# A change to a kernel

A Trainium2 kernel in Tile for eight cores. Each change is traced through the code before it is run; then its result is given, and at the end why.

## The inputs

From the reference program:

~~~python
kernel_name = 'mk_perceiver_d1_seqx_r2_ba9054'
~~~

The reference program's inputs, by name, type and shape, before any split over the cores:

~~~text
x: bfloat16 [64, 32, 512]
ctx_1024: bfloat16 [64, 257, 512]
mask_Bx1x1xS2_fk0: bfloat16 [64, 1, 1, 257]
L0_xattn_Wq: bfloat16 [512, 512]
L0_xattn_bq: bfloat16 [512]
L0_xattn_Wk: bfloat16 [512, 512]
L0_xattn_bk: bfloat16 [512]
L0_xattn_Wv: bfloat16 [512, 512]
L0_xattn_bv: bfloat16 [512]
L0_xattn_Wo: bfloat16 [512, 512]
L0_xattn_bo: bfloat16 [512]
L0_attn_in_proj_w: bfloat16 [512, 2048]
L0_attn_conv_w: bfloat16 [1024, 1, 4]
L0_attn_conv_b: bfloat16 [1024]
L0_attn_x_proj_w: bfloat16 [1024, 33]
L0_attn_dt_w: bfloat16 [1024]
L0_attn_dt_b: bfloat16 [1024]
L0_attn_A_log: bfloat16 [1024, 16]
L0_attn_D: bfloat16 [1024]
L0_attn_out_proj_w: bfloat16 [1024, 512]
L0_ffn_w1: bfloat16 [2048, 512]
L0_ffn_b1: bfloat16 [2048]
L0_ffn_w2: bfloat16 [512, 2048]
L0_ffn_b2: bfloat16 [512]
~~~

## The kernel

This version passes the check below. Parts that the changes do not touch are left out, as marked.

~~~python
import ml_dtypes
import numpy as np
import concourse.bass as bass
import concourse.tile as tile
from concourse import mybir
AF = mybir.ActivationFunctionType
OP = mybir.AluOpType
AX = mybir.AxisListType
BF = mybir.dt.bfloat16
F32 = mybir.dt.float32
PSUM = bass.MemoryType.PSUM
DRAM = bass.MemoryType.DRAM
R = 8
NB = 8
T = 32
D = 512
KEYS = 257
G = 4
E = 1024
N = 16
FT = 16
MAGIC = 12582912.0
# ... lines 23 to 33 left out
def _tables():
# ... lines 35 to 37 left out
    ident = np.eye(128)
# ... lines 39 to 43 left out
def kernel(tc, ins, outs):
    nc = tc.nc
    PE, V, S, P, SY = nc.tensor, nc.vector, nc.scalar, nc.gpsimd, nc.sync
# ... lines 47 to 52 left out
    dr = tc.tile_pool(name="dr", bufs=1, space=DRAM)
    with cst as c, dr as dp:
        ta = c.tile([128, 256], BF, name="ta")
        ident, bmask = ta[:, 0:128], ta[:, 128:256]
        identf = c.tile([128, 128], F32, name="identf")
        onesf = c.tile([128, 128], F32, name="onesf")
        onesb = c.tile([1, 128], BF, name="onesb")
        x_sb = c.tile([128, 2, D], BF, name="x_sb")
        x2 = c.tile([128, 2, D], F32, name="x2")
# ... lines 62 to 69 stand in the diff
        res = c.tile([128, 2, D], BF, name="res")
        resg0 = c.tile([128, R, D], BF, name="resg0")
        resg1 = c.tile([128, R, D], BF, name="resg1")
# ... lines 73 to 85 stand in the diff
        al = c.tile([128, 8, N], BF, name="al")
        V.memset(onesf[:], 1.0)
        V.memset(onesb[:], 1.0)
        V.memset(eps_t[:, 0:1], EPS_LN)
# ... lines 90 to 95 stand in the diff
            shared_outs=[wg[:], wsg[:], mxg[:], mxg2[:], resg0[:], resg1[:]],
            sems=5,
        ) as cc:
            sem_w, sem_m1, sem_m2, sem_r0, sem_r1 = cc.sems
            def layernorm(pool, src, stats, dst, ai):
                V.bn_stats(stats[:, 0:6], src)
                V.bn_aggr(stats[:, 6:8], stats[:, 0:6])
# ... lines 103 to 112 stand in the diff
                tc.tile_pool(name="as", bufs=2, space=PSUM) as p_s,
                tc.tile_pool(name="apv", bufs=1, space=PSUM) as p_pv,
            ):
                ctxl = at.tile([8, D], BF, name="ctxl")
                wmine = at.tile([128, 2048], BF, name="wmine")
                KTl = at.tile([128, G, NB], BF, name="KTl")
                ctxTl = at.tile([128, 4, NB], BF, name="ctxTl")
                wq = at.tile([128, 4, D], BF, name="wq", tag="e4")
                wk = at.tile([128, 4, D], BF, name="wk")
                wv = at.tile([128, 4, D], BF, name="wv")
                wo = at.tile([128, 4, D], BF, name="wo")
                bo = at.tile([1, D], BF, name="bo")
                bqkv = at.tile([12, 128], BF, name="bqkv")
                bT = at.tile([128, 12], F32, name="bT")
                Vl = at.tile([8, D], BF, name="Vl")
                Vlms = [at.tile([128, 2, G, 128], BF, name=f"Vlm{i}") for i in range(2)]
                Pls = [at.tile([128, 128], BF, name=f"Pl{i}") for i in range(2)]
                mk = at.tile([128, NB, KEYS], BF, name="mk")
                xn = at.tile([128, 2, D], BF, name="xn", tag="e2")
                xnT = at.tile([128, 4, 256], BF, name="xnT")
# ... lines 133 to 139 stand in the diff
                def load_ctx(b):
# ... lines 141 to 165 stand in the diff
                    SY.dma_start(out=dtb[:], in_=ins["L0_attn_dt_b"][:].partition_broadcast(128))
                    SY.dma_start(out=tb[:], in_=tab_b[:, :])
# ... lines 168 to 218 stand in the diff
                SY.dma_start(out=w2n[:], in_=ins["L0_ffn_w2"][:, :])
                def weights_quant():
                    V.tensor_reduce(ws[:, 0:2], w1n[:], AX.X, OP.max, apply_absolute_value=True)
                    V.tensor_reduce(ws[0:64, 2:3], w2n[:], AX.X, OP.max, apply_absolute_value=True)
# ... lines 223 to 228 stand in the diff
                        w1f = at.tile([128, D], F32, name="w1f", tag=f"wf2{j}")
                        P.tensor_scalar(w1f[:], w1n[:, j], ws[:, 6 + j:7 + j], MAGIC, OP.mult, OP.add)
                        P.tensor_scalar(w1i[:, j], w1f[:], -MAGIC, 1.0, OP.add, OP.mult)
                    p1 = p_mm.tile([128, 1024], BF, name="mm")
                    for j in range(2):
                        for k in range(4):
                            PE.transpose(p1[:, k * 256 + j * 128:k * 256 + j * 128 + 128],
                                         w1i[:, j, k * 128:(k + 1) * 128], ident)
                    V.tensor_scalar(wmine[:, 0:1024], p1[:], 127.0, -128.0, OP.min, OP.max)
                    w2i = at.tile([64, 2048], BF, name="w2i", tag="wi")
                    for j in range(4):
                        s = slice(512 * j, 512 * j + 512)
                        w2f = at.tile([64, 512], F32, name="w2f", tag=f"wf2{j % 2}")
                        P.tensor_scalar(w2f[:], w2n[:, s], ws[0:64, 8:9], MAGIC, OP.mult, OP.add)
                        P.tensor_scalar(w2i[:, s], w2f[:], -MAGIC, 1.0, OP.add, OP.mult)
                    p2 = p_mm.tile([128, 1024], BF, name="mm")
# ... lines 245 to 265 stand in the diff
                    for e in range(8):
                        PE.transpose(pt[:, e * 128:(e + 1) * 128], alr[:, e].rearrange("p b n -> p (b n)"), ident)
                    S.activation(Abc[:], pt[:], AF.Exp)
                ctxTs, KTs, VVs, st_b = {}, {}, {}, {}
                def ctx_t(b):
                    if b not in ctx:
                        load_ctx(b)
                    ctxTs[b] = aw.tile([128, 4, 256], BF, name="ctxT")
                    pc = p_tr.tile([128, 1024], BF, name="tr")
                    for k in range(4):
                        for j in range(2):
# ... lines 277 to 282 stand in the diff
                        pk = p_mm.tile([128, 512], F32, name="mm")
                        for g in (2 * gp, 2 * gp + 1):
                            for k in range(4):
                                PE.matmul(pk[:, (g % 2) * 256:(g % 2) * 256 + 256], wk[:, k, g * 128:(g + 1) * 128],
                                          ctxTs[b][:, k, :], start=(k == 0), stop=(k == 3))
# ... lines 288 to 294 stand in the diff
                def v_proj(b):
                    VV = VVs[b] = aw.tile([128, 2, D], BF, name="VV")
                    for j in range(2):
                        pv = p_mm.tile([128, 512], F32, name="mm")
                        for k in range(4):
                            PE.matmul(pv[:], ctxTs[b][:, k, j * 128:(j + 1) * 128], wv[:, k, :],
                                      start=(k == 0), stop=(k == 3))
                        S.activation(VV[:, j, :], pv[:], AF.Copy)
                def scores(b, gs):
# ... lines 304 to 309 left out
                    mkf, Pb, sm, _ = st_b[b]
# ... lines 311 to 326 left out
                    pt0 = p_tp.tile([128, 1024], BF, name="tp")
# ... lines 328 to 338 left out
                def pv_out(b):
                    PT, PTl = st_b[b]
                    po = p_pv.tile([128, G, 128], F32, name="pv")
                    for g in range(G):
                        for k in range(2):
                            PE.matmul(po[:, g, :], VVs[b][:, k, g * 128:(g + 1) * 128], PT[:, k, g, :],
                                      start=(k == 0), stop=False)
                        PE.matmul(po[:, g, :], Vlms[b // 2 % 2][:, b % 2, g, :], PTl[:], start=False, stop=True)
                    for h in range(4):
                        s = slice(32 * h, 32 * h + 32)
                        V.tensor_tensor(OT[s].rearrange("p g (t b) -> p g t b", b=NB)[:, :, :, b],
                                        po[s, :, 32 * h:32 * h + 32],
# ... lines 351 to 359 stand in the diff
                        if b:
                            pv_out(b - 1)
# ... lines 362 to 378 stand in the diff
                    for g in range(G):
                        PE.matmul(pp[:], OT[:, g, a * 128:(a + 1) * 128], wo[:, g, :],
# ... lines 381 to 389 stand in the diff
                uT = m.tile([128, 8, 24 + 256], BF, name="uT")
                xcT = m.tile([128, 8, 256], BF, name="xcT")
                zT = m.tile([128, 8, 256], BF, name="zT")
                zt = m.tile([128, 4, 128], BF, name="zt")
                bc_ = m.tile([128, 2, 33], F32, name="bc_")
# ... lines 395 to 400 left out
                dt = m.tile([128, 2, E], BF, name="dt")
                dtp = m.tile([128, 2, E], F32, name="dtp")
                dtx = m.tile([128, 2, E], BF, name="dtx")
                yvT = m.tile([128, 8, 256], BF, name="yvT")
                st = m.tile([128, 2, 8], F32, name="st")
                ph = tc.tile_pool(name="mps", bufs=2, space=PSUM)
# ... lines 407 to 412 stand in the diff
                        pt = bank("mm", BF)
                        for k in range(4):
                            PE.transpose(pt[:, k * 128:(k + 1) * 128], xn2[:, a, k * 128:(k + 1) * 128], ident)
                        V.tensor_copy(xnT2[:, :, sl[a]], pt[:, 0:512].rearrange("p (k t) -> p k t", k=4))
                    def proj(a, q, off, tag):
                        pu = bank(tag)
                        for e in range(4):
                            for k in range(4):
                                o = off + (4 * q + e) * 128
                                PE.matmul(pu[:, e * 128:(e + 1) * 128], win[:, k, o:o + 128], xnT2[:, k, sl[a]],
                                          start=(k == 0), stop=(k == 3))
                        return pu
                    def u_proj(a):
                        for q in range(2):
                            pu = proj(a, q, 0, f"h{q}")
                            o = uT[:, 4 * q:4 * q + 4, 24 + a * 128:152 + a * 128]
                            i = pu[:].rearrange("p (e t) -> p e t", e=4)
                            if q == 0:
# ... lines 431 to 462 stand in the diff
                        px = bank("h0" if a == 0 else "mm", BF)
                        for e in range(8):
                            PE.transpose(px[:, e * 128:(e + 1) * 128], xcT[:, e, sl[a]], ident)
                        V.tensor_tensor(dtx[:, a], dt[:, a], px[:], OP.mult)
                        V.tensor_tensor(b3(Cx[:, a]), b3(bmask), bc_[:, a, 16:32].unsqueeze(1).to_broadcast([128, NB, N]), OP.mult)
                        pct = bank("mm", BF)
                        PE.transpose(pct[:, 0:128], Cx[:, a], ident)
                        V.tensor_copy(Cm[:, a], pct[:, 0:128])
                        V.tensor_tensor(cbd[:, a, 0:16], bc_[:, a, 0:16], bc_[:, a, 16:32], OP.mult)
                        V.tensor_reduce(cbd[:, a, 16:17], cbd[:, a, 0:16], AX.X, OP.add)
                        V.tensor_scalar(dcb[:, a], ident, cbd[:, a, 16:17], None, OP.mult)
                    dAs = {}
                    def make_dA(t):
                        db = mw.tile([128, E], BF, name="db")
                        q0 = (t % 16) * NB
                        SY.dma_start(out=db[:], in_=dt[q0:q0 + NB, t // 16].unsqueeze(1).to_broadcast([NB, N, E]))
# ... lines 479 to 496 stand in the diff
                        a, tl = t // 16, t % 16
                        if t % 8 == 0:
                            py = bank("y")
                            toks = slice(t * 8, t * 8 + 64)
                            for e in range(8):
# ... lines 502 to 507 left out
                        for hf in range(2):
# ... lines 509 to 512 left out
                            if t < T - 1:
                                hh = bank(f"h{hf}")
                                PE.matmul(hh[:], Wd[:, a, tl * 128:(tl + 1) * 128], dtx[:, a, s], start=True, stop=(t == 0))
                                if t > 0:
                                    PE.matmul(hh[:], ident, g[:], start=False, stop=True)
                                h_prev[hf] = hh
                            if t > 0:
                                for e in range(4):
                                    o = (4 * hf + e) * 64 + (t % 8) * 8
# ... lines 522 to 530 stand in the diff
                        if tl == 15:
                            po = bank("mm")
                            for e in range(8):
# ... lines 534 to 568 stand in the diff
                                    OP.subtract, OP.mult)
                V.tensor_tensor(mxs[:, 4:5], mxs[:, 2:3], mxs[:, 3:4], OP.max)
                def global_max(src, gathered, sem, dst):
                    inc = cc.remote_dma_broadcast_einops(gathered[:], src, remote_sem=sem, repeat="R p f -> S p R f")
                    cc.wait_inc(sem, inc, acquire=[gathered[:]])
                    V.tensor_reduce(hm[:, FT:FT + 1], gathered[:, :, 0], AX.X, OP.max)
                    V.tensor_scalar(dgm[:], identf[:], hm[:, FT:FT + 1], None, OP.mult)
                    ps = p_sm.tile([128, 128], F32, name="sm")
                    PE.matmul(ps[:], onesf[:], dgm[:], start=True, stop=True)
                    V.tensor_reduce(hm[:, FT + 1:FT + 2], ps[:], AX.X, OP.max)
# ... lines 579 to 584 stand in the diff
                        S.activation(ln3[:, a], ln3[:, a], AF.Identity, bias=magic[:], scale=q[:, 1:2])
                    else:
                        V.tensor_scalar(ln3[:, a], ln3[:, a], q[:, 1:2], MAGIC, OP.mult, OP.add)
                    V.tensor_scalar(xi[:, a], ln3[:, a], MAGIC, MAGIC, OP.max, OP.subtract)
                    for k in range(4):
                        PE.transpose(px[:, a * 512 + k * 128:a * 512 + k * 128 + 128],
                                     xi[:, a, k * 128:(k + 1) * 128], ident)
# ... lines 592 to 602 stand in the diff
                    for j in range(2):
                        for k in range(4):
                            PE.matmul(pm[:, j * 256:(j + 1) * 256],
                                      wg[:, r, k * 256 + j * 128:k * 256 + j * 128 + 128], xiT[:, k, :],
                                      start=(k == 0), stop=(k == 3))
                    for j in range(2):
                        S.activation(u[:, 2 * r + j, :], pm[:, j * 256:(j + 1) * 256], AF.Relu,
                                     bias=b1[:, 3, 2 * r + j:2 * r + j + 1], scale=wsg[:, r, j:j + 1])
# ... lines 611 to 617 stand in the diff
                P.tensor_scalar(r8(sc2[:]), sw2, q[:, 2:3], 1.0, OP.mult, OP.mult)
                P.tensor_tensor(b2i[:], b2i[:], sc2[:], OP.mult)
                for a in range(2):
                    P.tensor_tensor(x3b[:, a], x3[:, a], b2i[:], OP.add)
                for i in range(8):
                    s = u[:, 2 * i:2 * i + 2, :]
                    if i % 2:
                        S.activation(s, s, AF.Identity, bias=magic[:], scale=q[:, 4:5])
                    else:
                        V.tensor_scalar(s, s, q[:, 4:5], MAGIC, OP.mult, OP.add)
                    V.tensor_scalar(hi[:, 2 * i:2 * i + 2, :], s, MAGIC + 255.0, MAGIC, OP.min, OP.subtract)
                for a in range(2):
                    pm = p_mm.tile([128, 512], F32, name="mm")
# ... lines 631 to 638 stand in the diff
        ov = out[:, :, :].rearrange("(r b) (a t) d -> a t b r d", r=R, a=2)
        for a, rg in ((0, resg0), (1, resg1)):
            for r in range(R):
                (SY if r % 2 else S).dma_start(out=ov[a, :, :, r], in_=rg[:, r])
~~~

## The check

Each version is built for the chip and then run in the instruction-level simulator with its race detector on. The run must end, and the outputs must be finite and agree with the reference within bounds. A version can fail by a data race, a semaphore race, a deadlock, NaN or inf, wrong values, a read of memory that it has not written, or a refusal by the build. The simulator fills memory that was never written with NaN and refuses most reads of bytes that still belong to an earlier tile. Tile gives a tile its slot at its first write; tiles of one tag take their slots in the order in which the code first writes them, while other ready work may be reordered; a deadlock over slots is found when the kernel is built.

## Change 1, to the kernel above

~~~diff
--- before.py
+++ after.py
@@ -62,8 +62,8 @@
         x3 = c.tile([128, 2, D], F32, name="x3")
         eps_t = c.tile([128, 2], F32, name="eps_t")
         wg = c.tile([128, R, 2048], BF, name="wg")
-        wsg = c.tile([128, R, 66], F32, name="wsg")
-        wsmine = c.tile([128, 66], F32, name="wsmine")
+        wsg = c.tile([128, R, 132], F32, name="wsg")
+        wsmine = c.tile([128, 132], F32, name="wsmine")
         mxs = c.tile([128, 8], F32, name="mxs")
         mxg = c.tile([128, R, 1], F32, name="mxg")
         mxg2 = c.tile([128, R, 1], F32, name="mxg2")
@@ -73,13 +73,17 @@
         win = c.tile([128, 4, 2 * E], BF, name="win")
         wout = c.tile([128, 8, D], BF, name="wout")
         wxp = c.tile([128, 8, 33], BF, name="wxp")
-        cw6 = c.tile([128, 8, 6], BF, name="cw6")
-        cbd8 = c.tile([16, 128], BF, name="cbd8")
+        cw6 = c.tile([128, 8, 6], F32, name="cw6")
+        cbd8 = c.tile([8, 768], BF, name="cbd8")
         cdiag = c.tile([128, 8, 6, 128], BF, name="cdiag")
-        onesw = c.tile([128, 128], BF, name="onesw")
+        onesw = c.tile([128, 512], BF, name="onesw")
         tb = c.tile([128, 2048], BF, name="tb")
         b1n = c.tile([16, 128], BF, name="b1n")
         b2 = c.tile([128, D], BF, name="b2")
+        b2r = c.tile([128, D], F32, name="b2r")
+        b1 = c.tile([128, 4, FT], F32, name="b1")
+        magic = c.tile([128, 1], F32, name="magic")
+        V.memset(magic[:], MAGIC)
         dtw = c.tile([128, E], BF, name="dtw")
         dtb = c.tile([128, E], BF, name="dtb")
         Abc = c.tile([128, E], BF, name="Abc")
@@ -90,6 +94,9 @@
         V.memset(eps_t[:, 1:2], -0.5)
         V.memset(onesw[:], 1.0)
         SY.dma_start(out=ta[:], in_=tab_a[:, :])
+        SY.dma_start(out=cbd8[:, 0:512], in_=ins["L0_attn_conv_w"][:, 0, :].rearrange("(k p) m -> k (p m)", p=128))
+        SY.dma_start(out=cbd8[:, 512:640], in_=ins["L0_attn_conv_b"][:].rearrange("(k p) -> k p", p=128))
+        SY.dma_start(out=cbd8[:, 640:768], in_=ins["L0_attn_D"][:].rearrange("(k p) -> k p", p=128))
         SY.dma_start(out=x_sb[:], in_=ins["x"][:, :, :].rearrange("b (a t) d -> t b a d", a=2))
         with tc.collective(
             replica_groups=groups,
@@ -103,10 +110,13 @@
                 P.tensor_tensor(stats[:, 7:8], stats[:, 7:8], eps_t[:, 0:1], OP.add)
                 P.tensor_tensor(stats[:, 7:8], stats[:, 7:8], eps_t[:, 1:2], OP.pow)
                 V.tensor_scalar(dst, src, stats[:, 6:7], stats[:, 7:8], OP.subtract, OP.mult)
+            def warm(tile_, n):
+                for _ in range(n):
+                    PE.matmul(tile_[:], onesw[:, 0:128], onesw[:], start=True, stop=True)
             with (
                 tc.tile_pool(name="att", bufs=1) as at,
                 tc.tile_pool(name="attw", bufs=2) as aw,
-                tc.tile_pool(name="attc", bufs=4) as ac,
+                tc.tile_pool(name="attc", bufs=3) as ac,
                 tc.tile_pool(name="atr", bufs=1, space=PSUM) as p_tr,
                 tc.tile_pool(name="atp", bufs=1, space=PSUM) as p_tp,
                 tc.tile_pool(name="amm", bufs=3, space=PSUM) as p_mm,
@@ -133,7 +143,7 @@
                 Qb = at.tile([128, NB, G, 4, T], BF, name="Qb")
                 OT = at.tile([128, G, 256], BF, name="OT")
                 ws = at.tile([128, 12], F32, name="ws")
-                dg = at.tile([64, 64], F32, name="dg")
+                dg = at.tile([64, 128], F32, name="dg")
                 w_in = lambda k: ins[k][:, :].rearrange("(k p) m -> p k m", p=128)
                 c_in = ins["ctx_1024"]
                 ctx = {}
@@ -141,25 +151,21 @@
                     ctx[b] = ac.tile([128, 2, D], BF, name="ctx")
                     SY.dma_start(
                         out=ctx[b][:], in_=c_in[b, 0:256, :].rearrange("(k p) d -> p k d", p=128))
-                load_ctx(0)
-                SY.dma_start(out=wk[:], in_=w_in("L0_xattn_Wk"))
-                load_ctx(1)
-                SY.dma_start(out=wv[:], in_=w_in("L0_xattn_Wv"))
                 for i, nm in enumerate(("bq", "bk", "bv")):
                     SY.dma_start(out=bqkv[4 * i:4 * i + 4, :],
                                  in_=ins["L0_xattn_" + nm][:].rearrange("(g p) -> g p", p=128))
+                load_ctx(0)
+                SY.dma_start(out=wk[:], in_=w_in("L0_xattn_Wk"))
+                SY.dma_start(out=wq[:], in_=w_in("L0_xattn_Wq"))
                 SY.dma_start(out=ctxl[:], in_=c_in[:, 256, :])
-                SY.dma_start(out=wq[:], in_=w_in("L0_xattn_Wq"))
+                load_ctx(1)
+                SY.dma_start(out=wv[:], in_=w_in("L0_xattn_Wv"))
                 SY.dma_start(out=mk[:], in_=ins["mask_Bx1x1xS2_fk0"][:, 0, 0, :].partition_broadcast(128))
                 load_ctx(2)
-                load_ctx(3)
-                SY.dma_start(out=cw6[:, :, 0:4], in_=ins["L0_attn_conv_w"][:, 0, :].rearrange("(k p) m -> p k m", p=128))
-                SY.dma_start(out=cbd8[0:8, :], in_=ins["L0_attn_conv_b"][:].rearrange("(k p) -> k p", p=128))
-                SY.dma_start(out=cbd8[8:16, :], in_=ins["L0_attn_D"][:].rearrange("(k p) -> k p", p=128))
                 SY.dma_start(out=al[:], in_=ins["L0_attn_A_log"][:, :].rearrange("(k p) m -> p k m", p=128))
-                SY.dma_start(out=wo[:], in_=w_in("L0_xattn_Wo"))
-                SY.dma_start(out=bo[:], in_=ins["L0_xattn_bo"][None, :])
                 def late_loads():
+                    SY.dma_start(out=wo[:], in_=w_in("L0_xattn_Wo"))
+                    SY.dma_start(out=bo[:], in_=ins["L0_xattn_bo"][None, :])
                     SY.dma_start(out=win[:], in_=ins["L0_attn_in_proj_w"][:, :].rearrange("(k p) m -> p k m", p=128))
                     SY.dma_start(out=wxp[:], in_=ins["L0_attn_x_proj_w"][:, :].rearrange("(k p) m -> p k m", p=128))
                     SY.dma_start(out=dtw[:], in_=ins["L0_attn_dt_w"][:].partition_broadcast(128))
@@ -168,51 +174,60 @@
                     SY.dma_start(out=b1n[:], in_=ins["L0_ffn_b1"][:].rearrange("(f p) -> f p", p=128))
                     SY.dma_start(out=b2[:], in_=ins["L0_ffn_b2"][:].partition_broadcast(128))
                     SY.dma_start(out=wout[:], in_=ins["L0_attn_out_proj_w"][:, :].rearrange("(k p) m -> p k m", p=128))
-                P.memset(Qb[:], 0.0)
-                for v_ in Vlms + Pls:
-                    P.memset(v_[:], 0.0)
+                V.memset(Qb[:], 0.0)
                 V.tensor_copy(identf[:], ident)
-                ptb = p_tr.tile([128, 1024], BF, name="tr")
-                PE.transpose(ptb[:, 0:12], bqkv[:], ident[0:12, 0:12])
-                V.tensor_copy(bT[:], ptb[:, 0:12])
                 st = at.tile([128, 2, 8], F32, name="st")
                 for a in range(2):
                     layernorm(at, x_sb[:, a], st[:, a], xn[:, a], a)
-                pt = p_tr.tile([128, 1024], BF, name="tr")
-                for a in range(2):
+                for v_ in Vlms + Pls:
+                    P.memset(v_[:], 0.0)
+                ptb = p_tp.tile([128, 1024], BF, name="tp")
+                PE.transpose(ptb[:, 0:12], bqkv[:], ident[0:12, 0:12])
+                for k in range(6):
+                    src = cbd8[:, k:512:4] if k < 4 else cbd8[:, 128 * k:128 * k + 128]
+                    PE.transpose(ptb[:, 16 + 8 * k:24 + 8 * k], src, ident[0:8, 0:8])
+                V.tensor_copy(bT[:], ptb[:, 0:12])
+                V.tensor_copy(cw6[:], ptb[:, 16:64].rearrange("p (k e) -> p e k", k=6))
+                V.tensor_scalar(bT[:, 0:4], bT[:, 0:4], float(1.0 / np.sqrt(32.0)), None, OP.mult)
+                warm(p_s.tile([128, 512], F32, name="s"), 10)
+                def q_proj():
+                    pt = p_tp.tile([128, 1024], BF, name="tp")
+                    for a in range(2):
+                        for k in range(4):
+                            PE.transpose(pt[:, k * 256 + a * 128:k * 256 + a * 128 + 128],
+                                         xn[:, a, k * 128:(k + 1) * 128], ident)
+                    V.tensor_copy(xnT[:].rearrange("p k t -> p (k t)"), pt[:])
+                    for gp in range(2):
+                        pq = p_mm.tile([128, 512], F32, name="mm")
+                        for g in (2 * gp, 2 * gp + 1):
+                            for k in range(4):
+                                PE.matmul(pq[:, (g % 2) * 256:(g % 2) * 256 + 256], wq[:, k, g * 128:(g + 1) * 128],
+                                          xnT[:, k, :], start=(k == 0), stop=(k == 3))
+                        for g in (2 * gp, 2 * gp + 1):
+                            for h in range(4):
+                                s = slice(32 * h, 32 * h + 32)
+                                o = Qb[s, :, g, h, :]
+                                i = pq[s, (g % 2) * 256:(g % 2) * 256 + 256].rearrange("p (t b) -> p b t", b=NB)
+                                if h % 2:
+                                    V.tensor_scalar(o, i, float(1.0 / np.sqrt(32.0)), bT[s, g:g + 1], OP.mult, OP.add)
+                                else:
+                                    S.activation(o, i, AF.Identity, bias=bT[s, g:g + 1], scale=float(1.0 / np.sqrt(32.0)))
+                def leftover():
+                    pl = p_tp.tile([128, 1024], BF, name="tp")
                     for k in range(4):
-                        PE.transpose(pt[:, k * 256 + a * 128:k * 256 + a * 128 + 128],
-                                     xn[:, a, k * 128:(k + 1) * 128], ident)
-                V.tensor_copy(xnT[:].rearrange("p k t -> p (k t)"), pt[:])
-                V.tensor_scalar(bT[:, 0:4], bT[:, 0:4], float(1.0 / np.sqrt(32.0)), None, OP.mult)
-                for g in range(G):
-                    pq = p_mm.tile([128, 512], F32, name="mm")
+                        PE.transpose(pl[:, k * 8:k * 8 + 8], ctxl[:, k * 128:(k + 1) * 128], ident[0:8, 0:8])
+                    V.tensor_copy(ctxTl[:].rearrange("p k b -> p (k b)"), pl[:, 0:32])
+                    pk = p_mm.tile([128, 512], F32, name="mm")
+                    for g in range(G):
+                        for k in range(4):
+                            PE.matmul(pk[:, g * 8:g * 8 + 8], wk[:, k, g * 128:(g + 1) * 128], ctxTl[:, k, :],
+                                      start=(k == 0), stop=(k == 3))
+                    V.tensor_tensor(KTl[:], pk[:, 0:32].rearrange("p (g b) -> p g b", g=G),
+                                    bT[:, 4:8].unsqueeze(2).to_broadcast([128, G, NB]), OP.add)
+                    pv = p_mm.tile([128, 512], F32, name="mm")
                     for k in range(4):
-                        PE.matmul(pq[:, 0:256], wq[:, k, g * 128:(g + 1) * 128], xnT[:, k, :],
-                                  start=(k == 0), stop=(k == 3))
-                    for h in range(4):
-                        s = slice(32 * h, 32 * h + 32)
-                        o = Qb[s, :, g, h, :]
-                        i = pq[s, 0:256].rearrange("p (t b) -> p b t", b=NB)
-                        if h % 2:
-                            V.tensor_scalar(o, i, float(1.0 / np.sqrt(32.0)), bT[s, g:g + 1], OP.mult, OP.add)
-                        else:
-                            S.activation(o, i, AF.Identity, bias=bT[s, g:g + 1], scale=float(1.0 / np.sqrt(32.0)))
-                pl = p_tr.tile([128, 1024], BF, name="tr")
-                for k in range(4):
-                    PE.transpose(pl[:, k * 8:k * 8 + 8], ctxl[:, k * 128:(k + 1) * 128], ident[0:8, 0:8])
-                V.tensor_copy(ctxTl[:].rearrange("p k b -> p (k b)"), pl[:, 0:32])
-                pk = p_mm.tile([128, 512], F32, name="mm")
-                for g in range(G):
-                    for k in range(4):
-                        PE.matmul(pk[:, g * 8:g * 8 + 8], wk[:, k, g * 128:(g + 1) * 128], ctxTl[:, k, :],
-                                  start=(k == 0), stop=(k == 3))
-                V.tensor_tensor(KTl[:], pk[:, 0:32].rearrange("p (g b) -> p g b", g=G),
-                                bT[:, 4:8].unsqueeze(2).to_broadcast([128, G, NB]), OP.add)
-                pv = p_mm.tile([128, 512], F32, name="mm")
-                for k in range(4):
-                    PE.matmul(pv[0:8, :], ctxTl[:, k, :], wv[:, k, :], start=(k == 0), stop=(k == 3))
-                V.tensor_copy(Vl[:], pv[0:8, :])
+                        PE.matmul(pv[0:8, :], ctxTl[:, k, :], wv[:, k, :], start=(k == 0), stop=(k == 3))
+                    V.tensor_copy(Vl[:], pv[0:8, :])
                 w1n = at.tile([128, 2, D], BF, name="w1n", tag="e2")
                 w2n = at.tile([64, 2048], BF, name="w2n", tag="e4")
                 SY.dma_start(out=w1n[:], in_=ins["L0_ffn_w1"][:, :].rearrange("(j p) d -> p j d", p=128))
@@ -223,6 +238,7 @@
                     V.memset(ws[64:128, 2:3], 1.0)
                     V.tensor_scalar(ws[:, 3:6], ws[:, 0:3], EPS_Q, float(1.0 / 127.0), OP.max, OP.mult)
                     V.reciprocal(ws[:, 6:9], ws[:, 3:6])
+                    V.tensor_copy(wsmine[:, 2:4], ws[:, 6:8])
                     V.tensor_copy(wsmine[:, 0:2], ws[:, 3:5])
                     w1i = at.tile([128, 2, D], BF, name="w1i", tag="wi")
                     for j in range(2):
@@ -245,21 +261,15 @@
                     for f in range(FT):
                         PE.transpose(p2[:, f * 64:(f + 1) * 64], w2i[:, f * 128:(f + 1) * 128], ident[0:64, 0:64])
                     V.tensor_scalar(wmine[:, 1024:2048], p2[:], 127.0, -128.0, OP.min, OP.max)
-                    V.tensor_scalar(dg[:], identf[0:64, 0:64], ws[0:64, 5:6], None, OP.mult)
+                    V.tensor_scalar(dg[:, 0:64], identf[0:64, 0:64], ws[0:64, 5:6], None, OP.mult)
+                    V.tensor_scalar(dg[:, 64:128], identf[0:64, 0:64], ws[0:64, 8:9], None, OP.mult)
                     p3 = p_mm.tile([128, 512], F32, name="mm")
-                    PE.matmul(p3[:, 0:64], onesf[0:64, :], dg[:], start=True, stop=True)
-                    V.tensor_copy(wsmine[:, 2:66], p3[:, 0:64])
+                    PE.matmul(p3[:, 0:128], onesf[0:64, :], dg[:], start=True, stop=True)
+                    V.tensor_copy(wsmine[:, 4:132], p3[:, 0:128])
                     inc = cc.remote_dma_broadcast_einops(wg[:], wmine[:], remote_sem=sem_w, repeat="R p f -> S p R f")
                     inc += cc.remote_dma_broadcast_einops(wsg[:], wsmine[:], remote_sem=sem_w, repeat="R p f -> S p R f")
                     cc.wait_inc(sem_w, inc, acquire=[wg[:], wsg[:]])
                 def mamba_params():
-                    pt = p_mm.tile([128, 1024], BF, name="mm")
-                    PE.transpose(pt[:, 0:16], cbd8[:], ident[0:16, 0:16])
-                    V.tensor_copy(cw6[:, :, 4], pt[:, 0:8])
-                    V.tensor_copy(cw6[:, :, 5], pt[:, 8:16])
-                    for e in range(8):
-                        V.tensor_tensor(cdiag[:, e], ident.unsqueeze(1).to_broadcast([128, 6, 128]),
-                                        cw6[:, e, :].unsqueeze(2).to_broadcast([128, 6, 128]), OP.mult)
                     alr = at.tile([128, 8, NB, N], BF, name="alr")
                     P.tensor_copy(alr[:], al[:].unsqueeze(2).to_broadcast([128, 8, NB, N]))
                     pt = p_mm.tile([128, 1024], BF, name="mm")
@@ -277,6 +287,8 @@
                             PE.transpose(pc[:, k * 256 + j * 128:k * 256 + j * 128 + 128],
                                          ctx[b][:, j, k * 128:(k + 1) * 128], ident)
                     V.tensor_copy(ctxTs[b][:].rearrange("p k t -> p (k t)"), pc[:])
+                    if 3 <= b + 2 < NB:
+                        load_ctx(b + 2)
                 def k_proj(b):
                     KT = KTs[b] = aw.tile([128, G, KEYS], BF, name="KT")
                     for gp in range(2):
@@ -288,7 +300,8 @@
                         for g in (2 * gp, 2 * gp + 1):
                             S.activation(KT[:, g, 0:256], pk[:, (g % 2) * 256:(g % 2) * 256 + 256],
                                          AF.Identity, bias=bT[:, 4 + g:5 + g])
-                    P.tensor_copy(KT[:, :, 256], KTl[:, :, b])
+                def left_kv(b):
+                    P.tensor_copy(KTs[b][:, :, 256], KTl[:, :, b])
                     if b % 2 == 0:
                         for g in range(G):
                             SY.dma_start(out=Vlms[b // 2 % 2][g:g + 1, :, g, :], in_=Vl[b:b + 2, g * 128:(g + 1) * 128])
@@ -351,9 +364,16 @@
                                         bT[s, 8:12].unsqueeze(2).to_broadcast([32, G, T]), OP.add)
                 ctx_t(0)
                 k_proj(0)
+                q_proj()
+                leftover()
+                left_kv(0)
+                ctx_t(1)
                 v_proj(0)
-                ctx_t(1)
                 late_loads()
+                with tc.high_priority(-400):
+                    for e in range(8):
+                        for k in range(6):
+                            V.tensor_scalar(cdiag[:, e, k], ident, cw6[:, e, k:k + 1], None, OP.mult)
                 with tc.manual_schedule(engines={mybir.EngineType.PE}):
                     for b in range(NB):
                         scores(b, (0, 1))
@@ -362,17 +382,22 @@
                         scores(b, (2, 3))
                         if b + 1 < NB:
                             k_proj(b + 1)
+                            left_kv(b + 1)
                             v_proj(b + 1)
+                        if b == 2:
+                            with tc.high_priority(-600):
+                                mamba_params()
                         if b == 4:
                             with tc.high_priority(-600):
                                 weights_quant()
-                        if b == 5:
-                            with tc.high_priority(-600):
-                                mamba_params()
+                        if b == NB - 1:
+                            warm(p_mm.tile([128, 512], F32, name="mm"), 6)
                         p_trans(b)
                         if b + 2 < NB:
                             ctx_t(b + 2)
+                    warm(p_mm.tile([128, 512], F32, name="mm"), 4)
                     pv_out(NB - 1)
+                    warm(p_mm.tile([128, 512], F32, name="mm"), 4)
                 for a in range(2):
                     pp = p_mm.tile([128, 512], F32, name="mm")
                     PE.matmul(pp[:], onesb[:], bo[:], start=True, stop=False)
@@ -381,9 +406,9 @@
                                   start=False, stop=(g == 3))
                     V.tensor_tensor(x2[:, a], pp[:], x_sb[:, a], OP.add)
             with (
-                tc.tile_pool(name="mam", bufs=1) as m,
-                tc.tile_pool(name="mdA", bufs=4) as mw,
-                tc.tile_pool(name="mg", bufs=2) as mg,
+                tc.tile_pool(name="mam", bufs=1, reuse_waits="tile") as m,
+                tc.tile_pool(name="mdA", bufs=4, reuse_waits="tile") as mw,
+                tc.tile_pool(name="mg", bufs=2, reuse_waits="tile") as mg,
             ):
                 xn2 = m.tile([128, 2, D], BF, name="xn2")
                 xnT2 = m.tile([128, 4, 256], BF, name="xnT2")
@@ -407,6 +432,13 @@
                 with ph as pp:
                     bank = lambda tag, dt_=F32: pp.tile([128, 512 if dt_ == F32 else 1024], dt_, name=f"ps_{tag}", tag=tag)
                     P.memset(uT[:, :, 0:24], 0.0)
+                    P.tensor_tensor(b2r[:].rearrange("p (r d) -> p r d", r=R), b2[:].rearrange("p (r d) -> p r d", r=R),
+                                    wsg[:, :, 68:132], OP.mult)
+                    pb = pp.tile([128, 1024], BF, name="ps_mm", tag="mm")
+                    PE.transpose(pb[:, 0:16], b1n[:], ident[0:16, 0:16])
+                    V.tensor_copy(b1[:, 0, :], pb[:, 0:16])
+                    b1f = lambda i: b1[:, i, :].rearrange("p (r j) -> p r j", j=2)
+                    P.tensor_tensor(b1f(2), b1f(0), wsg[:, :, 2:4], OP.mult)
                     sl = [slice(0, 128), slice(128, 256)]
                     def norm_in(a):
                         layernorm(m, x2[:, a], st[:, a], xn2[:, a], a)
@@ -431,32 +463,29 @@
                                 V.tensor_copy(o, i)
                             else:
                                 S.activation(o, i, AF.Copy)
-                    def conv(a):
-                        for q in range(2):
-                            pc = bank("y")
-                            for e4 in range(4):
-                                e = 4 * q + e4
-                                for k in range(4):
-                                    PE.matmul(pc[:, e4 * 128:(e4 + 1) * 128], cdiag[:, e, k, :],
-                                              uT[:, e, a * 128 + k * 8:a * 128 + k * 8 + 128], start=(k == 0), stop=False)
-                                PE.matmul(pc[:, e4 * 128:(e4 + 1) * 128], cdiag[:, e, 4, :], onesw[:],
-                                          start=False, stop=True)
-                            S.activation(xcT[:, 4 * q:4 * q + 4, sl[a]], pc[:].rearrange("p (e t) -> p e t", e=4), AF.Silu)
-                    def z_proj(a):
-                        for q in range(2):
-                            pz = proj(a, q, E, "mm")
-                            S.activation(zt[:], pz[:].rearrange("p (e t) -> p e t", e=4), AF.Tanh, scale=0.5)
-                            V.scalar_tensor_tensor(zT[:, 4 * q:4 * q + 4, sl[a]], zt[:], 1.0,
-                                                   pz[:].rearrange("p (e t) -> p e t", e=4), OP.add, OP.mult)
+                    def conv(a, q):
+                        pc = bank("y")
+                        for e4 in range(4):
+                            e = 4 * q + e4
+                            for k in range(4):
+                                PE.matmul(pc[:, e4 * 128:(e4 + 1) * 128], cdiag[:, e, k, :],
+                                          uT[:, e, a * 128 + k * 8:a * 128 + k * 8 + 128], start=(k == 0), stop=False)
+                            PE.matmul(pc[:, e4 * 128:(e4 + 1) * 128], cdiag[:, e, 4, :], onesw[:, 0:128],
+                                      start=False, stop=True)
+                        S.activation(xcT[:, 4 * q:4 * q + 4, sl[a]], pc[:].rearrange("p (e t) -> p e t", e=4), AF.Silu)
+                    def z_proj(a, q):
+                        pz = proj(a, q, E, "mm")
+                        S.activation(zt[:], pz[:].rearrange("p (e t) -> p e t", e=4), AF.Tanh, scale=0.5)
+                        V.scalar_tensor_tensor(zT[:, 4 * q:4 * q + 4, sl[a]], zt[:], 1.0,
+                                               pz[:].rearrange("p (e t) -> p e t", e=4), OP.add, OP.mult)
                     def x_proj(a):
                         px = bank("mm")
                         for e in range(8):
                             PE.matmul(px[:, 0:33], xcT[:, e, sl[a]], wxp[:, e, :], start=(e == 0), stop=(e == 7))
                         V.tensor_copy(bc_[:, a, :], px[:, 0:33])
                         V.scalar_tensor_tensor(dtp[:, a], dtw[:], bc_[:, a, 32:33], dtb[:], OP.mult, OP.add)
-                        S.activation(dt[:, a], dtp[:, a], AF.Softplus)
+                    b3 = lambda ap: ap.rearrange("p (b n) -> p b n", b=NB)
                     def operators(a):
-                        b3 = lambda ap: ap.rearrange("p (b n) -> p b n", b=NB)
                         V.tensor_tensor(b3(Bx[:, a]), b3(bmask), bc_[:, a, 0:16].unsqueeze(1).to_broadcast([128, NB, N]), OP.mult)
                         V.tensor_tensor(Wd[:, a].rearrange("p (t m) -> p t m", t=16), tb[:].rearrange("p (t m) -> p t m", t=16),
                                         Bx[:, a].unsqueeze(1).to_broadcast([128, 16, 128]), OP.mult)
@@ -479,18 +508,26 @@
                         (V if t % 3 == 1 else P).tensor_tensor(db[:], db[:], Abc[:], OP.mult)
                         dAs[t] = mw.tile([128, E], BF, name="da")
                         S.activation(dAs[t][:], db[:], AF.Exp, scale=-1.0)
-                    norm_in(0)
-                    norm_in(1)
-                    u_proj(0)
-                    u_proj(1)
-                    conv(0)
-                    x_proj(0)
-                    conv(1)
-                    operators(0)
                     AHEAD = 3
-                    for t in range(1, 1 + AHEAD):
-                        make_dA(t)
-                    x_proj(1)
+                    with tc.manual_schedule(engines={mybir.EngineType.PE, mybir.EngineType.Activation}):
+                        warm(bank("y"), 6)
+                        norm_in(0)
+                        norm_in(1)
+                        u_proj(0)
+                        u_proj(1)
+                        conv(0, 0)
+                        conv(0, 1)
+                        conv(1, 0)
+                        x_proj(0)
+                        conv(1, 1)
+                        x_proj(1)
+                        S.activation(dt[:, 0], dtp[:, 0], AF.Softplus)
+                        S.activation(dt[:, 1], dtp[:, 1], AF.Softplus)
+                        operators(0)
+                        z_proj(0, 0)
+                        z_proj(0, 1)
+                        for t in range(1, 1 + AHEAD):
+                            make_dA(t)
                     h_prev = [None, None]
                     py = None
                     for t in range(T):
@@ -522,9 +559,9 @@
                                     PE.matmul(py[:, o:o + 8], g[:, e * 128:(e + 1) * 128], Cm[:, a, tl * 8:tl * 8 + 8],
                                               start=False, stop=(t % 8 == 7 and hf == 1 and e == 3))
                         if t == 1:
-                            z_proj(0)
                             operators(1)
-                            z_proj(1)
+                            z_proj(1, 0)
+                            z_proj(1, 1)
                         if t % 8 == 7:
                             V.scalar_tensor_tensor(yvT[:, :, toks], py[:].rearrange("p (e t) -> p e t", e=8), 0.5,
                                                    zT[:, :, toks], OP.mult, OP.mult)
@@ -534,35 +571,30 @@
                                 PE.matmul(po[:], yvT[:, e, sl[a]], wout[:, e, :], start=(e == 0), stop=(e == 7))
                             V.tensor_tensor_reduce(x3[:, a], po[:], x2[:, a], 1.0, -3.0e38, OP.add, OP.max, mxs[:, a:a + 1])
             with (
-                tc.tile_pool(name="ffn", bufs=1) as f_,
+                tc.tile_pool(name="ffn", bufs=1, reuse_waits="tile") as f_,
                 tc.tile_pool(name="ftr", bufs=1, space=PSUM) as p_tr,
                 tc.tile_pool(name="fsm", bufs=1, space=PSUM) as p_sm,
                 tc.tile_pool(name="fmm", bufs=3, space=PSUM) as p_mm,
+                tc.tile_pool(name="fw", bufs=1, space=PSUM) as p_w,
+                tc.manual_schedule(engines={mybir.EngineType.PE}),
             ):
                 ln3 = f_.tile([128, 2, D], F32, name="ln3")
                 xi = f_.tile([128, 2, D], BF, name="xi")
                 xiT = f_.tile([128, 4, 256], BF, name="xiT")
                 u = f_.tile([128, FT, 256], F32, name="u")
                 hi = f_.tile([128, FT, 256], BF, name="hi")
-                b1 = f_.tile([128, 4, FT], F32, name="b1")
                 b2i = f_.tile([128, D], F32, name="b2i")
                 sc2 = f_.tile([128, D], F32, name="sc2")
                 x3b = f_.tile([128, 2, D], F32, name="x3b")
-                b2r = f_.tile([128, D], F32, name="b2r")
                 dgm = f_.tile([128, 128], F32, name="dgm")
                 q = f_.tile([128, 8], F32, name="q")
                 hm = f_.tile([128, FT + 2], F32, name="hm")
-                magic = f_.tile([128, 1], F32, name="magic")
-                V.memset(magic[:], MAGIC)
-                pb = p_tr.tile([128, 1024], BF, name="tr")
-                PE.transpose(pb[:, 0:16], b1n[:], ident[0:16, 0:16])
-                V.tensor_copy(b1[:, 0, :], pb[:, 0:16])
                 sw1 = wsg[:, :, 0:2]
-                sw2 = wsg[:, :, 2:66]
+                sw2 = wsg[:, :, 4:68]
                 r8 = lambda ap: ap.rearrange("p (r d) -> p r d", r=R)
-                V.reciprocal(r8(b2r[:]), sw2)
-                P.tensor_tensor(b2r[:], b2r[:], b2[:], OP.mult)
                 st = f_.tile([128, 2, 8], F32, name="st")
+                scratch = p_w.tile([128, 512], F32, name="w")
+                warm(scratch, 16)
                 for a in range(2):
                     layernorm(f_, x3[:, a], st[:, a], ln3[:, a], a)
                     V.tensor_scalar(mxs[:, 2 + a:3 + a], mxs[:, a:a + 1], st[:, a, 6:7], st[:, a, 7:8],
@@ -579,6 +611,7 @@
                     V.tensor_scalar(dst[:, 0:1], hm[:, FT + 1:FT + 2], EPS_Q, float(1.0 / 255.0), OP.max, OP.mult)
                     V.reciprocal(dst[:, 1:2], dst[:, 0:1])
                 global_max(mxs[:, 4:5], mxg, sem_m1, q[:, 0:2])
+                warm(scratch, 8)
                 px = p_tr.tile([128, 1024], BF, name="tr")
                 for a in range(2):
                     if a:
@@ -592,11 +625,8 @@
                     V.tensor_scalar(xiT[:, :, a * 128:(a + 1) * 128],
                                     px[:, a * 512:(a + 1) * 512].rearrange("p (k t) -> p k t", k=4),
                                     255.0, None, OP.min)
-                b1f = lambda i: b1[:, i, :].rearrange("p (r j) -> p r j", j=2)
-                V.tensor_scalar(b1f(1), sw1, q[:, 0:1], None, OP.mult)
-                V.reciprocal(b1[:, 2, :], b1[:, 1, :])
-                V.tensor_tensor(b1[:, 1, :], b1[:, 0, :], b1[:, 2, :], OP.mult)
-                V.tensor_scalar(b1[:, 1, :], b1[:, 1, :], MAGIC, MAGIC, OP.add, OP.subtract)
+                V.tensor_scalar(b1[:, 1, :], b1[:, 2, :], q[:, 1:2], MAGIC, OP.mult, OP.add)
+                V.tensor_scalar(b1[:, 1, :], b1[:, 1, :], -MAGIC, None, OP.add)
                 V.tensor_tensor(b1f(3), b1f(1), sw1, OP.mult)
                 for r in range(R):
                     pm = p_mm.tile([128, 512], F32, name="mm")
@@ -611,7 +641,9 @@
                     V.tensor_reduce(hm[:, 2 * r:2 * r + 2], u[:, 2 * r:2 * r + 2, :], AX.X, OP.max)
                 V.tensor_reduce(mxs[:, 5:6], hm[:, 0:FT], AX.X, OP.max)
                 V.tensor_tensor(mxs[:, 5:6], mxs[:, 5:6], q[:, 0:1], OP.mult)
+                warm(scratch, 8)
                 global_max(mxs[:, 5:6], mxg2, sem_m2, q[:, 2:4])
+                warm(scratch, 8)
                 V.tensor_tensor(q[:, 4:5], q[:, 0:1], q[:, 3:4], OP.mult)
                 V.tensor_scalar(b2i[:], b2r[:], q[:, 3:4], MAGIC, OP.mult, OP.add)
                 P.tensor_scalar(b2i[:], b2i[:], -MAGIC, 1.0, OP.add, OP.mult)
@@ -631,8 +663,11 @@
                     for f in range(FT):
                         PE.matmul(pm[:], hi[:, f, a * 128:(a + 1) * 128], wg[:, :, 1024 + f * 64:1024 + (f + 1) * 64],
                                   start=(f == 0), stop=(f == FT - 1))
-                    V.tensor_tensor(ln3[:, a], pm[:], sc2[:], OP.mult)
-                    V.tensor_tensor(res[:, a], ln3[:, a], x3b[:, a], OP.add)
+                    hs = (slice(0, 256), slice(256, 512))
+                    for s in hs:
+                        V.tensor_tensor(ln3[:, a, s], pm[:, s], sc2[:, s], OP.mult)
+                    for s in hs:
+                        V.tensor_tensor(res[:, a, s], ln3[:, a, s], x3b[:, a, s], OP.add)
                     rg, sm_ = (resg0, sem_r0) if a == 0 else (resg1, sem_r1)
                     inc = cc.remote_dma_broadcast_einops(rg[:], res[:, a], remote_sem=sm_, repeat="R p f -> S p R f")
                     cc.wait_inc(sm_, inc, acquire=[rg[:]])
~~~

### Trace

1. Diff in order.
 - Constants: `wsg`/`wsmine` 66→132 columns; `cw6` F32; `cbd8` [8,768]; `onesw` 512 wide; `b2r`, `b1`, `magic` move into pool `c`.
 - Loads: three early `cbd8` DMAs; `warm` added; `attc` 4→3; load order changed; `wo`/`bo` go to `late_loads`.
 - Attention prologue: bias and conv transposes in `tp`; `q_proj`, `leftover`, `left_kv` become functions.
 - `weights_quant` also sends reciprocals; `mamba_params` loses `cdiag` and moves to b==2.
 - Mamba: `reuse_waits="tile"`, early `b2r` and `b1[:,2]`, conv and z split by q, manual PE and Activation order.
 - FFN: manual PE, bank `w`, reciprocals taken from `wsg`, halved epilogue.

2. Who writes `wsmine`? `ws[:, 3:6]` are scales and `ws[:, 6:9]` reciprocals. Columns 0:2 come from `ws[:, 3:5]`, 2:4 from `ws[:, 6:8]`, 4:132 from `p3[:, 0:128]`. `dg[:, 0:64]` holds `ws[0:64, 5:6]` on the diagonal, `dg[:, 64:128]` holds `ws[0:64, 8:9]`. So 4:68 is the w2 scale and 68:132 its reciprocal. 2+2+128 = 132, no hole. Readers: `sw1` 0:2, the Relu's `scale=wsg[:, r, j:j + 1]` 0:2, `sw2` 4:68, `b1f(2)` 2:4, `b2r` 68:132. All agree.

3. Does the bias arithmetic still match? Old: round(b1 / (sw1·q0)). New: `b1f(2)` = b1·(1/sw1), then times `q[:, 1:2]` (the reciprocal of q0) plus MAGIC, stored in F32, then `-MAGIC`. It is the same quantity up to a last-bit difference, with the rounding still in the F32 store. `b2r` = b2·(1/sw2), as before. Shapes: `b2` as r=8, d=64 against `wsg[:, :, 68:132]` [128,8,64]; `b1f` r=8, j=2 against [128,8,2].

4. Is `wsg` read before it arrives? The new P reads come after `cc.wait_inc(sem_w, inc, acquire=[wg[:], wsg[:]])` in code, and the acquire names `wsg`. Each core's `sem_w` sends precede that wait, and neither of them needs the later P read, so no cross-core cycle forms.

5. Does `cbd8` hold what the transposes expect? Row k holds 128·4 contiguous weights, p·4+m. `cbd8[:, k:512:4]` for k=0 takes 0,4,…,508: 128 elements; for k=3, 3,…,511. For k=4 and 5 the ranges are 512:640 and 640:768. Outputs go to `ptb` columns 16+8k, the last 56:64. The copy `"p (k e) -> p e k"` fills all of `cw6` [128,8,6]. The Trainium skill's PSUM page says a 2-byte transpose writes pairs as whole words and clears the bank's bits but not its data; counts 12 and 8 are even, starts 0,16,…,56 are 4-byte aligned, so nothing is lost. `cw6` in F32 serves as the scalar for all 48 `cdiag` writes, before `conv` reads them.

6. Ctx slots, three buffers. Loads 0,1,2 fill them. `ctx_t(0)` loads nothing since b+2 = 2. `ctx_t(1)` loads 3 into the slot of ctx 0, whose readers were `ctx_t(0)`'s transposes. `ctx_t(2)` at loop b=0 loads 4; `ctx_t(5)` loads 7; `ctx_t(6)` and `ctx_t(7)` load none. No key is missing. `ctxT` has two slots: 0 and 1 are written before the loop, and `ctx_t(2)` waits for `v_proj(0)`, already issued.

7. `w1n` shares tag `e2` with `xn`, `w2n` shares `e4` with `wq`, and both DMAs are now written before the call `q_proj()` that reads `xn` and `wq`. Does a DMA overwrite them or block? A tile's release depends on all its accessors, including `q_proj`'s transposes and matmuls written later. The DMA therefore waits. `q_proj` needs `xn`, `wq`, `tp` and `mm`, none dependent on `w1n` or `w2n`, and other ready SY loads may go ahead. No overwrite and no cycle.

8. PSUM in attention: tr 1, tp 1, mm 3, s 2, pv 1 = 8. Tag `tp` order: `ptb`, `q_proj`'s `pt`, `leftover`'s `pl`, then `p_trans`'s `pt0`; each predecessor is drained by V. In `q_proj`, the second g's `start` clears the bank's bits, but the first g has finished, so its sums stay. V and S read the same `pq` bank under Tile's dependency tracking. Warm tiles have no reader and release on their own matmuls.

9. Leftover key: `k_proj(0)`, `q_proj`, `leftover`, `left_kv(0)`. Column 256 of `KTs[0]` is written after `KTl` and before `scores(0)`. `left_kv(4)` in trip b=3 rewrites `Vlms[0]` after `pv_out(1)` has been issued; `pv_out(3)` uses `Vlms[1]`. The P memsets of `Vlms` still precede the first DMA.

10. Can manual PE order deadlock? In attention `mamba_params` at b=2 waits on `al` and P's copy; `weights_quant` at b=4 waits on `w1n`/`w2n`. Neither needs later PE work. In Mamba tag `y` takes warm, (0,0), (0,1), (1,0), (1,1), each drained by a Silu in that same order; `x_proj(0)` follows the Silus for a=0. `h0` takes two `u_proj` tiles, then `operators(0)`. `mm` takes pb, two norms, two x, pct, two z, all drained by V, or by ACT in order. Both Softplus calls follow both `x_proj`, and precede `operators(0)` and `make_dA`. No backward edge appears. FFN order matches its data flow, with 6 banks.

11. `z_proj(0,0)` and `(0,1)` fill zT for a=0 before t=7 reads it; a=1 follows at t=1. `b3` is defined before both `operators` calls. `b1f` stays visible in the FFN block.

12. Space: `c` grows by 2112+264+96+1280+768+2048+256+4 = 6828 bytes before padding; attention changes by −2048+256. Net about 5 KB. The visible attention-phase tiles come to roughly 198,500 bytes against about 212,992, but the tiles in `scores` and other unprinted lines are unknown, so the total cannot be formed. No printed line shows overflow.

13. `reuse_waits="tile"`: Mamba tiles may land on `wmine` while its broadcast reads it. The option's name indicates waits per former tile; its internals are not printed, so nothing is rested on them. The halved epilogue writes 0:256 and 256:512, covering `res[:, a]` before its send.

14. Weighing: no certain fault was found. The riskiest new access is the early `w1n`/`w2n` DMA over `xn` and `wq`, closed by the release that waits for every accessor in `q_proj`. The remaining doubt is SBUF space. The forecast is a pass.

Verdict before the run: it passes the check (chance of passing: 79 in 100).

### Result

The version passed the check.

## Why change 1 passed

A near version read memory that it had not written, or went out of bounds:

~~~text
concourse.bass_interp.WorkerFailure: Worker process crashed during simulation: 1 (exit code 1), 2 (exit code 1), 3 (exit code 1), 4 (exit code 1), 6 (exit code 1), 7 (exit code 1)
Worker 1 raised RuntimeError: Attempt to read data for sbuf tensor KTl_173 (id: 42) accessed memory that's uninitialized
(The other workers' errors are in this exception's `raised`, and on stderr.)
~~~

From that version to this one:

~~~diff
--- before.py
+++ after.py
@@ -301,5 +301,6 @@
                             S.activation(KT[:, g, 0:256], pk[:, (g % 2) * 256:(g % 2) * 256 + 256],
                                          AF.Identity, bias=bT[:, 4 + g:5 + g])
-                    P.tensor_copy(KT[:, :, 256], KTl[:, :, b])
+                def left_kv(b):
+                    P.tensor_copy(KTs[b][:, :, 256], KTl[:, :, b])
                     if b % 2 == 0:
                         for g in range(G):
@@ -366,4 +367,5 @@
                 q_proj()
                 leftover()
+                left_kv(0)
                 ctx_t(1)
                 v_proj(0)
@@ -381,4 +383,5 @@
                         if b + 1 < NB:
                             k_proj(b + 1)
+                            left_kv(b + 1)
                             v_proj(b + 1)
                         if b == 2:
~~~

The near version broke at the leftover key. The change moves the code that writes `KTl` and `Vl` into `leftover()`, called after `k_proj(0)`. In the near version `k_proj` itself held `P.tensor_copy(KT[:, :, 256], KTl[:, :, b])`, so `k_proj(0)` read `KTl` in the code before `V.tensor_tensor(KTl[:], ...)` had written it. Its message names that tensor: "sbuf tensor KTl_173" was read while "uninitialized". Tile derives an order from the accesses in the order the code writes them, so a read traced before the first write gets no producer to wait for.

The present version puts that copy and the `Vlms` loads from `Vl` in `left_kv(b)`, and calls `left_kv(0)` straight after `leftover()`. Both tiles are then written in the code before their first read, and Tile can place the waits. `left_kv(0)` also stands before the loop, so column 256 of `KTs[0]` is filled before `scores(0, ...)`; later trips call `left_kv(b + 1)` after `k_proj(b + 1)`.

The deciding rule is the check's: a copy may not read memory never written, as the message shows. In the kernel before the change, the `KTl` and `Vl` writes stood before the first `k_proj(0)`, which protected the same copy. The pass settles nothing about the chip.

The trace in hindsight. The forecast was right. Step 9 decided it: `k_proj(0)`, `q_proj`, `leftover`, `left_kv(0)` puts the `KTl` write before its first read. It does not mention that the `Vlms` DMAs read `Vl`, which the same order covers.

Step 3's "still in the F32 store" does not fit the old code: the old code added and subtracted MAGIC in one instruction, with no store between.

Step 10 is false where it says of the five `y` tiles "each drained by a Silu": the four `conv` tiles are, but the warm tile has no reader and is released by its own matmuls.

Step 12's 6828 bytes recount correctly, net 5036 with the attention tiles; it formed no total, since the `scores` lines are not printed. The pass settles that space doubt, and that the early `w1n`/`w2n` loads cause no failure in the check. Step 13 took the meaning of `reuse_waits="tile"` from its name.

To carry over. When straight-line setup becomes functions called later, list every read inside helpers called earlier, and check that each tile they read is written before that call in code order.
